# A change to a kernel

A Trainium2 kernel in raw Bass. Each change is traced through the code before it is run; then its result is given, and at the end why.

## The inputs

From the reference program:

~~~python
kernel_name = 'mk_conv_attn_hybrid_d2_conv_nhwc512_r2_369eb1'
~~~

The reference program's inputs, by name, type and shape:

~~~text
x: float32 [8, 32, 32, 256]
L0_conv_w_qkv: float32 [256, 768]
L0_conv_q_gamma: float32 [32]
L0_conv_q_beta: float32 [32]
L0_conv_k_gamma: float32 [32]
L0_conv_k_beta: float32 [32]
L1_attn_w_qkv: float32 [768, 256]
L1_attn_w_agg: float32 [256, 256]
L1_attn_b_agg: float32 [256]
L1_ffn_gate_weight: float32 [1, 256, 8]
L1_ffn_experts: float32 [8, 256, 256]
~~~

## The kernel

This version passes the check below. Parts that the changes do not touch are left out, as marked.

~~~python
import numpy as np
import concourse.bass as bass
from concourse import mybir
from contextlib import ExitStack
from dataclasses import dataclass, field
F32 = mybir.dt.float32
F32R = mybir.dt.float32r
I32 = mybir.dt.int32
U32 = mybir.dt.uint32
ALU = mybir.AluOpType
ACT = mybir.ActivationFunctionType
AX = mybir.AxisListType
P = 128
B = 8
N = 1024
C = 256
T = N // P
CH = C // P
H = 8
DH = C // H
HG = P // DH
G = H // HG
E = 8
M = N // E
GROUP = C // 32
BANK = 512
QB = 256
NQB = N // QB
BLOCK_UNITS = T
UNITS = G * NQB * BLOCK_UNITS
PAIRS = UNITS // 2
BLOCK_PAIRS = BLOCK_UNITS // 2
SINKHORN_ITERS = 8
LN_EPS = 1e-5
CLIP = 1e-6
PICKED = 6
LOOKAHEAD = 4
TILES = 2
PROBS = 4
DIRECT = 1
MAX_ROW = 3 * DH
RSQRT_SEED = 0x5F3759DF
SAFE_SCORE = 64.0
GROUPS = ((0, 4), (4, 7), (7, B))
def spread(steps, slots):
    rests = sum(x[1] for x in steps if x[0] == "rest")
    share = sum(WORK[x[0]] for x in steps if x[0] != "rest") / (slots - rests) or 1.0
    done, out = 0.0, [[] for _ in range(slots)]
    for x in steps:
        if x[0] == "rest":
            done += x[1]
        else:
            out[min(int(done + 1e-6), slots - 1)].append(x)
            done += WORK[x[0]] / share
    return out
def order(attend, front, store):
    store_part = {"agg", "store_stats", "store_rows", "z2T", "gate"}
    attend_part = {"resid"}
    steps = [("agg", 0), ("agg", 1), ("agg", 2), ("agg", 3), ("xT", 0, 0), ("xT", 0, 1), ("rest", 0.5),
             ("store_stats", 0), ("xT", 1, 0), ("agg", 4), ("xT", 1, 1), ("agg", 5), ("x_stats",), ("agg", 6),
             ("gmean",), ("agg", 7), ("store_rows", 0), ("gvar",), ("store_rows", 1), ("store_stats", 1),
             ("z2T", 0), ("store_rows", 2), ("z2T", 1), ("store_rows", 3), ("z2T", 2), ("rest", 1), ("z2T", 3),
             ("gate", 0), ("rest", 1), ("xn", 0), ("xn", 1), ("rest", 2), ("qk0", 0), ("store_rows", 4),
             ("gate", 1), ("z2T", 4), ("v0", 0), ("store_rows", 5), ("qk0", 1), ("gate", 2), ("store_rows", 6),
             ("gate", 3), ("v0", 1), ("store_rows", 7), ("z2T", 5), ("z2T", 6), ("gate", 4), ("qk0", 2), ("z2T", 7),
             ("gate", 5), ("x_sum",), ("v0", 2), ("gate", 6), ("resid", 0), ("qk0", 3), ("gate", 7), ("resid", 1),
             ("v0", 3), ("head_stats", 0), ("qk0", 4), ("v0", 4), ("resid", 2), ("qk0", 5), ("resid", 3), ("v0", 5),
             ("qk0", 6), ("resid", 4), ("v0", 6), ("qk0", 7), ("head_scale", 0), ("resid", 5), ("v0", 7),
             ("head_scale", 1), ("head_stats", 1), ("rest", 1), ("resid", 6), ("resid", 7), ("sumv",), ("qT", 0, 0),
             ("qT", 1, 0), ("head_scale", 2), ("head_scale", 3), ("rest", 3), ("qT", 0, 1), ("qT", 1, 1), ("dots",),
             ("rest", 1), ("lin", 0), ("lin", 1), ("lin", 2), ("lin", 3), ("front_stats", 0), ("lin", 4),
             ("lin", 5), ("lin", 6), ("lin", 7), ("rest", 1), ("front_stats", 1), ("front_rows", 0),
             ("front_rows", 1), ("front_rows", 2), ("rest", 1), ("front_rows", 3), ("rest", 1), ("zT", 0, 0),
             ("zT", 1, 0), ("proj", 0, 0), ("front_rows", 4), ("front_rows", 5), ("proj", 1, 0), ("square", 0, 0),
             ("proj", 2, 0), ("front_rows", 6), ("norms", 0, 0), ("square", 1, 0), ("proj", 3, 0),
             ("front_rows", 7), ("norms", 1, 0), ("square", 2, 0), ("zT", 0, 1), ("zT", 1, 1), ("norms", 2, 0),
             ("square", 3, 0), ("proj", 0, 1), ("proj", 1, 1), ("norms", 3, 0), ("square", 0, 1), ("v", 0),
             ("norms", 0, 1), ("square", 1, 1), ("v", 1), ("norms", 1, 1), ("proj", 2, 1), ("v", 2),
             ("square", 2, 1), ("proj", 3, 1), ("norms", 2, 1), ("square", 3, 1), ("v", 3), ("norms", 3, 1),
             ("rest", 2)]
    wanted = {"store": store, "attend": attend, "front": front, "rest": attend and front}
    part = {k: "store" for k in store_part} | {k: "attend" for k in attend_part} | {"rest": "rest"}
    return [x for x in steps if wanted[part.get(x[0], "front")]]
@dataclass(eq=False)
class Routing:
    groups: tuple
    def __post_init__(self):
        self.duos = [(g, e, tuple(range(b, min(b + TILES, stop)))) for g, (first, stop) in enumerate(self.groups)
                     for e in range(E) for b in range(first, stop, TILES)]
        self.duos_per_expert = [-(-(stop - first) // TILES) for first, stop in self.groups]
    def size(self, g):
        return self.groups[g][1] - self.groups[g][0]
    def scaled(self, g, it):
        return 5 * it + g * (5 * SINKHORN_ITERS + 1)
    def topped(self, g):
        return g * 3 * (M // 8)
    def same_batches_before(self, d):
        g, e, _ = self.duos[d]
        return d - self.duos_per_expert[g] if e else None
    def sinkhorn(self, g, first=0, stop=SINKHORN_ITERS):
        return [(kind, g, it) for it in range(first, stop) for kind in ("sums", "col_scale", "row_sums", "row_scale")]
    def selection(self, g):
        return [("rank", g)] + [("top", g, r, k) for r in range(M // 8) for k in range(3)] + [("lists", g), ("choose", g)]
    def experts(self, *groups):
        mine = [d for d, (g, _, _) in enumerate(self.duos) if g in groups]
        steps = [("pick", d) for d in mine[:LOOKAHEAD]]
        for i, d in enumerate(mine):
            steps.append(("turn", d))
            if i:
                steps += [("expert", d - 1), ("put", d - 1)]
            steps += [("pick", x) for x in mine[i + LOOKAHEAD:i + LOOKAHEAD + 1]]
        return steps + [("expert", mine[-1]), ("put", mine[-1])]
WORK = {"agg": 1.1, "store_stats": 0.5, "store_rows": 0.22, "z2T": 0.4, "gate": 0.4, "xT": 0.6, "x_stats": 0.4,
        "gmean": 0.3, "gvar": 0.21, "xn": 0.8, "x_sum": 0.2, "resid": 0.0, "qk0": 1.8, "v0": 0.9,
        "head_stats": 0.28, "head_scale": 0.8, "sumv": 0.9, "dots": 3.5, "qT": 0.5, "lin": 1.1, "front_stats": 0.5,
        "front_rows": 0.1, "zT": 0.9, "proj": 1.8, "v": 1.8, "square": 0, "norms": 0.5, "bound_rows": 0.5,
        "bound": 0.3}
BANKLESS = {"store_stats", "store_rows", "front_stats", "front_rows", "x_stats", "xn", "x_sum", "resid", "head_stats",
            "head_scale", "square", "bound_rows", "col_scale", "row_sums", "row_scale", "top", "pick", "put"}
def bank_uses(slots):
    return {s: k for k, s in enumerate(s for slot in slots for s in slot if s[1][0] not in BANKLESS)}
def hybrid_kernel(nc, x, w0, q_gamma, q_beta, k_gamma, k_beta, w1, wagg, bagg, wgate, wexp, out):
    tokens = nc.dram_tensor("tokens_scratch", (B * N, 2 * C), F32).ap()
    logits_d = nc.dram_tensor("logits_scratch", (B, P, T * E), F32).ap()
# ... lines 125 to 128 left out
    with ExitStack() as ctx:
        def sb(name, shape, dt=F32):
            return ctx.enter_context(nc.sbuf_tensor(name, shape, dt))
# ... lines 132 to 152 left out
def build_setup(nc, env):
# ... lines 154 to 156 left out
    with ExitStack() as ctx:
        def sem(name):
            return ctx.enter_context(nc.semaphore(name))
        w1_nat = ctx.enter_context(nc.sbuf_tensor("w1_nat", [P, 6, C], F32))
        wagg_nat = ctx.enter_context(nc.sbuf_tensor("wagg_nat", [P, CH, C], F32))
        bagg_row = ctx.enter_context(nc.sbuf_tensor("bagg_row", [1, C], F32))
        head_sum = ctx.enter_context(nc.sbuf_tensor("head_sum", [P, CH, 2 * H], F32))
        turned = [ctx.enter_context(nc.psum_tensor(f"turned{i}", [P, BANK], F32)) for i in range(5)]
# ... lines 165 to 169 left out
        def _(sp):
            sp.dma_start(w1_nat[:, :, :], env["w1"].rearrange("(c p) n -> p c n", p=P)).then_inc(to_turn_in, 16)
            sp.dma_start(wagg_nat[:, :, :], env["wagg"].rearrange("(c p) n -> p c n", p=P)).then_inc(to_turn_in, 16)
            sp.dma_start(w0_sb[:, :, :], env["w0"].rearrange("(c p) n -> p c n", p=P)).then_inc(w0_in, 16)
            sp.dma_start(env["x_sb"][:, :, :], env["x_v"][0, :, :, :]).then_inc(x_in, 16)
            sp.wait_ge(x_in, 16)
        @block.scalar
        def _(act):
            act.dma_start(bagg_row[:, :], env["bagg"].rearrange("(a n) -> a n", a=1)).then_inc(bias_in, 16)
            act.dma_start(gate_w[:, :, :], env["wgate"][0, :, :].rearrange("(c p) n -> p c n", p=P)).then_inc(small_in, 16)
            for col, v in enumerate(("q_gamma", "q_beta", "k_gamma", "k_beta")):
                for r in range(HG):
                    act.dma_start(gb[DH * r:DH * (r + 1), col:col + 1],
                                  env[v].rearrange("(n a) -> n a", a=1)).then_inc(small_in, 16)
            act.wait_ge(small_in, 16 * (1 + 4 * HG))
# ... lines 185 to 246 left out
    def __init__(self, engine, done):
        self.engine, self.done, self.count = engine, done, 0
    def __call__(self, instruction):
        instruction.then_inc(self.done, 1)
        self.count += 1
        self.engine.wait_ge(self.done, self.count)
def rsqrt(pool, link, v, y, half):
    link(pool.tensor_scalar(y.bitcast(I32), v.bitcast(I32), -0.5, float(RSQRT_SEED), ALU.mult, ALU.add))
    for _ in range(3):
        link(pool.tensor_tensor(half, y, y, ALU.mult))
        link(pool.tensor_tensor(half, half, v, ALU.mult))
        link(pool.tensor_scalar(half, half, -0.5, 1.5, ALU.mult, ALU.add))
        link(pool.tensor_tensor(y, y, half, ALU.mult))
def build_attention(nc, ctx, env):
    def sb(name, shape, dt=F32):
        return ctx.enter_context(nc.sbuf_tensor(name, shape, dt))
# ... lines 263 to 269 left out
    rows = sb("rows", [P, T, C])
# ... lines 271 to 320 left out
    score_ps = [ctx.enter_context(nc.psum_tensor(f"scores{i}", [P, HG * QB], F32)) for i in range(2)]
    acc_ps = [ctx.enter_context(nc.psum_tensor(f"acc{i}", [P, BANK], F32)) for i in range(2)]
    shared_ps = [ctx.enter_context(nc.psum_tensor(f"shared{i}", [P, BANK], F32)) for i in range(2)]
# ... lines 324 to 330 left out
    sems = {n: ctx.enter_context(nc.semaphore(n)) for n in names}
    nums = sorted(s.num for s in sems.values())
    assert nums == list(range(nums[0], nums[-1] + 1))
    picked_in, scattered = ([[ctx.enter_context(nc.semaphore(f"{n}{again}_{i}")) for i in range(PICKED)]
# ... lines 335 to 337 left out
    def ended():
        nc.all_engine_barrier()
        nc.gpsimd.sem_clear(range(nums[0], nums[-1] + 1))
        nc.all_engine_barrier()
    ended()
    routing = Routing(GROUPS)
    segments = [Segment(front=0)] + [Segment(attend=b, front=b + 1 if b + 1 < B else None, store=b - 1 if b else None)
                                     for b in range(B)] + [Segment(store=B - 1, last=True)]
    add_routing(routing, segments)
    build_segments(nc, env, segments, routing, first_x_loaded=True, shifted_by_max=False)
    ended()
    needs_shift = nc.values_load(shifted[0:1, 0:1], min_val=0, max_val=1)
    with nc.If(needs_shift > 0):
# ... lines 351 to 358 left out
        routing = Routing(((0, B),))
        steps = routing.sinkhorn(0) + routing.selection(0) + routing.experts(0)
        build_segments(nc, env, [Segment(chains=[(0, 1, steps)])], routing, first_x_loaded=False, shifted_by_max=True)
        ended()
def copy_group(sp, env, g):
    hi, lo, query_stack, key_stack, s = (env[k] for k in ("hi", "lo", "query_stack", "key_stack", "sems"))
    for r in range(HG):
        h, src = HG * g + r, slice(DH * r, DH * (r + 1))
        for quarter, q_part, k_part in ((0, hi, hi), (1, hi, lo), (2, lo, hi)):
            dst = slice(DH * quarter, DH * (quarter + 1))
            sp.dma_start(query_stack[dst, h, :].bitcast(F32), q_part[src, 2 * g, :]) \
              .then_inc(s[f"group_copied{g}"], 16)
            sp.dma_start(key_stack[dst, h, :].bitcast(F32), k_part[src, 2 * g + 1, :]) \
              .then_inc(s[f"group_copied{g}"], 16)
STACK_DMAS = 6 * HG * 16
def build_shift(nc, env):
# ... lines 375 to 377 left out
    TILES = HG * T * 2
    USES = TILES + 1
    def full(eng, k):
        eng.wait_ge(s[f"full{k % 2}"], k // 2 + 1)
        return shared_ps[k % 2]
    with nc.Block() as block:
        @block.sync
        def _(sp):
            copy_group(sp, env, 1)
            sp.dma_start(key_stack[MAX_ROW:MAX_ROW + 1, :, :].bitcast(F32).rearrange("p h (c n) -> p (h c) n", n=P),
                         ones[MAX_ROW:MAX_ROW + 1, :].unsqueeze(1).to_broadcast([1, H * N // P, P])) \
              .then_inc(s["one_row_in"], 16)
            sp.wait_ge(s["one_row_in"], 16)
            for g in range(G):
                k = g * USES + TILES
                sp.wait_ge(s[f"read{k % 2}"], k // 2 + 1)
                sp.dma_start(query_stack[MAX_ROW:MAX_ROW + 1, HG * g:HG * (g + 1), :].bitcast(F32),
                             max_rows[:, :]).then_inc(s[f"max_row_in{g}"], 16)
                sp.wait_ge(s[f"max_row_in{g}"], 16)
        @block.tensor
        def _(pe):
            pe.wait_ge(s["group_copied1"], STACK_DMAS)
            for g in range(G):
                for n in range(USES):
                    k = g * USES + n
                    r, qt, kh = n // (2 * T), n // 2 % T, n % 2
                    if k >= 2:
                        pe.wait_ge(s[f"read{k % 2}"], k // 2)
                    if n < TILES:
                        last = pe.matmul(shared_ps[k % 2][:, :],
                                         query_stack[0:MAX_ROW, HG * g + r, P * qt:P * (qt + 1)],
                                         key_stack[0:MAX_ROW, HG * g + r, BANK * kh:BANK * (kh + 1)],
                                         start=True, stop=True)
                    else:
                        pe.wait_ge(s["maxima_ready"], g + 1)
                        last = pe.transpose(shared_ps[k % 2][0:HG * T, 0:P], max1[:, :], ident[:, :])
                    last.then_inc(s[f"full{k % 2}"], 1)
        @block.vector
        def _(dve):
            for g in range(G):
                for n in range(USES):
                    k = g * USES + n
                    if n < TILES:
                        ps = full(dve, k)
                        dve.tensor_reduce(max2[:, n // 2, n % 2:n % 2 + 1], ps[:, :], AX.X, ALU.max) \
                           .then_inc(s[f"read{k % 2}"], 1)
                        continue
                    for j in (k - 2, k - 1):
                        dve.wait_ge(s[f"read{j % 2}"], j // 2 + 1)
                    dve.tensor_reduce(max1[:, :], max2[:, :, :], AX.X, ALU.max).then_inc(s["maxima_ready"], 1)
        @block.scalar
        def _(act):
            for g in range(G):
                k = g * USES + TILES
                if g:
                    act.wait_ge(s["max_row_in0"], 16)
                ps = full(act, k)
                act.activation(max_rows.bitcast(F32R), ps[0:HG * T, 0:P], ACT.Copy, scale=-1.0) \
                   .then_inc(s[f"read{k % 2}"], 1)
        @block.gpsimd
        def _(pool):
            for g in range(G):
                pool.wait_ge(s[f"max_row_in{g}"], 16)
@dataclass(eq=False)
class Segment:
    front: object = None
    attend: object = None
    store: object = None
    last: bool = False
    fronts: int = 0
    attends: int = 0
    stores: int = 0
    scaled_before: int = 0
    scaled_last_before: int = 0
    pool_quarters: int = 0
    chains: list = field(default_factory=list)
    tail_slots: int = 1
    earlier_front: object = None
    def has(self, part):
        return {"front": self.front, "attend": self.attend, "store": self.store}[part] is not None
    @property
    def groups(self):
        return self.attends + self.has("attend")
@dataclass(eq=False)
class Slot:
    pair: object
    steps: list
    @property
    def halves(self):
        middle = (len(self.steps) + 1) // 2
        return self.steps[:middle], self.steps[middle:]
def add_routing(routing, segments):
    plan = {5: [(0, PAIRS, routing.sinkhorn(0))],
            6: [(0, PAIRS, routing.selection(0))],
            7: [(16.5, 22, routing.sinkhorn(1)), (22, PAIRS, routing.selection(1)), (6, PAIRS, routing.experts(0))],
            8: [(0, 20, routing.experts(1)), (9, 13, routing.sinkhorn(2)), (13, 24, routing.selection(2)),
                (25, 40, routing.experts(2))]}
    for k, chains in plan.items():
        segments[k + 1].chains = chains
    segments[-1].tail_slots = 40
def merged(slots, chains):
    placed = [(k + i / len(slot), 0, x) for k, slot in enumerate(slots) for i, x in enumerate(slot)]
    for n, (first, stop, steps) in enumerate(chains):
        placed += [(first + (stop - first) * i / len(steps), n + 1, x) for i, x in enumerate(steps)]
    out = [[] for _ in slots]
    for at, _, x in sorted(placed, key=lambda p: p[:2]):
        out[int(at)].append(x)
    return out
def lay_out(segments, shifted_by_max):
    fronts = attends = stores = scaled = scaled_last = 0
    earlier_front = None
    plan = []
    for seg in segments:
        seg.fronts, seg.attends, seg.stores = fronts, attends, stores
        seg.scaled_before, seg.scaled_last_before = scaled, scaled_last
        seg.earlier_front = earlier_front
        seg.pool_quarters = 3 if seg.has("attend") else 2
        steps = order(seg.has("attend"), seg.has("front"), seg.has("store"))
        if shifted_by_max:
            steps = [x for x in steps if x[0] not in ("square", "norms")]
        elif seg.last:
            steps = [("bound_rows",), *steps, ("bound",)]
        dealt = (PAIRS if seg.has("front") else PAIRS // 2) if seg.has("attend") else 1
        dealt = spread(steps, dealt) + [[]] * (PAIRS - dealt if seg.has("attend") else seg.tail_slots - 1)
        for k, slot in enumerate(merged(dealt, seg.chains)):
            plan.append(Slot(PAIRS * attends + k if seg.has("attend") else None, [(seg, x) for x in slot]))
        if seg.has("front"):
            fronts += 1
            scaled += seg.pool_quarters
            scaled_last += 4 - seg.pool_quarters
            earlier_front = seg
        attends += seg.has("attend")
        stores += seg.has("store")
    return plan
def build_segments(nc, env, segments, routing, first_x_loaded, shifted_by_max):
    s = env["sems"]
    plan = lay_out(segments, shifted_by_max)
    stack = slice(0, MAX_ROW + shifted_by_max)
    pairs = sum(slot.pair is not None for slot in plan)
    units = 2 * pairs
    use = bank_uses([slot.steps for slot in plan])
    (key_stack, query_stack, hi, lo, v_all, x_sb, chan, rows, lin_out, resid, attn_T, probs, squares,
     qT, z2T, qk0, dots_sb, sumv_sb, x_sum, bn6, bn_x, mv, mv_x, small, ss, hr, hh, ln_v, ln_r, ln_h, ln_b,
     prob_sum, acc_sb, head_ones, norm_sq, norm_max, pair_max, bound, shifted, logits_sb, score_ps, acc_ps,
     shared_ps) = (env[k] for k in (
        "key_stack query_stack hi lo v_all x_sb chan rows lin_out resid attn_T probs squares "
        "qT z2T qk0 dots_sb sumv_sb x_sum bn6 bn_x mv mv_x small ss hr hh ln_v ln_r ln_h ln_b "
        "prob_sum acc_sb head_ones norm_sq norm_max pair_max bound shifted logits_sb score_ps acc_ps "
        "shared_ps").split())
    ident, ones, gn_mean, head_mask, w0_sb, w1T, waggT, bias, gate_w, gb = (env[k] for k in (
        "ident ones gn_mean head_mask w0_sb w1T waggT bias gate_w gb").split())
    (gates, col, col_r, row, row_r, slot_token, slot_gate, work, picked, picked_T, best, best_f, best_i, lists,
     from_first, chosen_f, expert_w, flip, first_token_f, tokens, out_rows) = (env[k] for k in (
        "gates col col_r row row_r slot_token slot_gate work picked picked_T best best_f best_i lists from_first "
        "chosen_f expert_w flip first_token_f tokens out_rows").split())
    squared_order = [x[1:] for x in order(True, True, True) if x[0] == "square"]
    x_preloaded = int(first_x_loaded)
    all_fronts = sum(seg.has("front") for seg in segments)
    all_attends = sum(seg.has("attend") for seg in segments)
    all_stores = sum(seg.has("store") for seg in segments)
    added = T - 1 - DIRECT
    last_front = next((seg for seg in reversed(segments) if seg.has("front")), None)
    store_of = {seg.store: seg for seg in segments if seg.has("store") and not shifted_by_max}
    home = {x: seg for slot in plan for seg, x in slot.steps if routing}
    def bank(seg, step):
        k = use[seg, step]
        return shared_ps[k % 2], k % 2, k // 2
    def await_full(eng, seg, *step):
        ps, i, nth = bank(seg, step)
        eng.wait_ge(s[f"full{i}"], nth + 1)
        return ps
    def read(instruction, seg, *step):
        instruction.then_inc(s[f"read{bank(seg, step)[1]}"], 1)
    def await_read(eng, seg, *step):
        _, i, nth = bank(seg, step)
        eng.wait_ge(s[f"read{i}"], nth + 1)
    def await_count(eng, name, count):
        if count:
            eng.wait_ge(s[name], count)
    picked_in, scattered = (env[k][shifted_by_max] for k in ("picked_in", "scattered"))
    def group_gates(g):
        return gates[:, routing.groups[g][0]:routing.groups[g][1]]
    def gates_by_tile(g):
        return work[:, 0:T * E * routing.size(g)].rearrange("p (t k b e) -> p t k b e", t=T // 2, k=2, e=E)
    def picked_before(d):
        return 16 * sum(len(routing.duos[n][2]) for n in range((d - 1) % PICKED, d, PICKED))
    def await_scattered(eng, d):
        eng.wait_ge(scattered[d % PICKED], picked_before(d + 1))
    def await_tiles_free(eng):
        if last_front:
            for t in range(T - 2, T):
                await_read(eng, last_front, "lin", t)
            for k in range(T // 2 - 2, T // 2):
                await_read(eng, last_front, "v", k)
    def await_hi_free(eng):
        await_count(eng, "group_copied0", STACK_DMAS * all_fronts)
    def scale_heads(eng, seg, quarter):
        for t in range(T // 4 * quarter, T // 4 * (quarter + 1)):
            await_read(eng, seg, "qk0", t)
            view = qk0[:, t, :].rearrange("p (h d) -> p h d", d=DH)
            last = eng.tensor_tensor(view, view, hr[:, t, :].unsqueeze(2).to_broadcast([P, 2 * H, DH]), ALU.mult)
        return last
    with nc.Block() as block:
        @block.sync
        def _(sp):
# ... lines 583 to 587 left out
            for n, seg in enumerate(segments):
                if seg.has("attend"):
                    await_count(sp, "weighed", UNITS * seg.attends)
                    if seg.earlier_front:
                        for h in range(2):
# ... lines 593 to 599 left out
                if routing and not seg.has("front") and (seg.has("attend") or not all_attends):
                    await_count(sp, "group_copied1", STACK_DMAS * all_attends)
                    sp.dma_start(expert_w, env["wexp"].rearrange("e (c p) o -> p e c o", p=P)) \
                      .then_inc(s["expert_w_in"], 16)
                if seg.has("store"):
# ... lines 605 to 612 left out
                    for h in range(2):
                        part = slice(T // 2 * h, T // 2 * (h + 1))
                        sp.wait_ge(s["z2_ready"], T * seg.stores + part.stop)
                        sp.dma_start(env["tok_v"][seg.store, :, part, C:2 * C], rows[:, part, :]) \
                          .then_inc(s[f"z_out{h}"], 16)
                    if shifted_by_max:
                        for t in range(T - 2, T):
                            await_read(sp, seg, "gate", t)
                        sp.dma_start(env["logits_d"][seg.store, :, :], logits_sb[:, :]).then_inc(s["logits_out"], 16)
                if seg.has("front"):
# ... lines 623 to 632 left out
                    copy_group(sp, env, 0)
            await_count(sp, "x_loaded", 16 * (all_fronts - x_preloaded))
            await_count(sp, "group_copied0", STACK_DMAS * all_fronts)
            await_count(sp, "group_copied1", STACK_DMAS * all_attends)
            await_count(sp, "v_copied1", 16 * all_attends)
            await_count(sp, "tokens_out", 64 * all_stores)
            await_count(sp, "z_out0", 16 * all_stores)
            await_count(sp, "z_out1", 16 * all_stores)
            await_count(sp, "logits_out", 16 * all_stores if shifted_by_max else 0)
            await_count(sp, "expert_w_in", 16 if routing else 0)
            await_count(sp, "gates_in", 16 if routing and not all_attends else 0)
        @block.tensor
        def _(pe):
            def front_of(a):
                return next((seg for seg in segments if seg.has("front")
                             and seg.fronts == a - 1 + segments[0].has("front")), None)
            def scores(u):
                a, g, qb, kt = u // UNITS, u % UNITS // (NQB * T), u // T % NQB, u % T
                if u % UNITS == 0:
                    await_count(pe, "group_copied0", STACK_DMAS * (a + segments[0].has("front")) if all_fronts else 0)
                if u % UNITS == UNITS // 2:
                    pe.wait_ge(s["group_copied1"], STACK_DMAS * (a + 1))
# ... lines 655 to 682 left out
            def total(blk):
                pe.wait_ge(s["summed"], 2 * added * (blk + 1))
                for r in range(HG):
                    last = pe.matmul(acc_ps[blk % 2][DH * r:DH * (r + 1), QB:2 * QB], ones[:, 0:DH],
                                     prob_sum[:, QB * r:QB * (r + 1)], start=False, stop=True,
                                     skip_group_check=True, tile_position=(0, DH * r))
                last.then_inc(s["blocks_done"], 1)
            def transposes(ps, *blocks):
                for j, m in enumerate(blocks):
                    last = pe.transpose(ps[:, P * j:P * (j + 1)], m, ident[:, :])
                return last
            def product(out, pairs):
                for j, (stationary, moving) in enumerate(pairs):
                    last = pe.matmul(out, stationary, moving, start=j == 0, stop=j == len(pairs) - 1)
                return last
            def step(seg, st):
# ... lines 699 to 706 left out
                if kind == "agg":
                    pe.wait_ge(s["attn_ready"], G * NQB * seg.stores + NQB * (G - 1) + at[0] // (QB // P) + 1)
                    last = product(ps[:, 0:C], [(attn_T[:, c, tok[at[0]]], waggT[:, c, :]) for c in range(CH)])
                elif kind == "z2T":
                    pe.wait_ge(s["z2_ready"], T * seg.stores + at[0] + 1)
                    last = transposes(ps, *(rows[:, at[0], half[c]] for c in range(CH)))
                elif kind == "gate":
                    await_read(pe, seg, "z2T", at[0])
                    last = product(ps[:, 0:E], [(z2T[:, c, tok[at[0]]], gate_w[:, c, :]) for c in range(CH)])
                elif kind == "xT":
                    c, h = at
                    await_count(pe, "x_loaded", 16 * (seg.fronts + 1 - x_preloaded))
                    last = transposes(ps, *(x_sb[:, 4 * h + j, half[c]] for j in range(4)))
                elif kind == "gmean":
# ... lines 721 to 774 left out
                    last = pe.transpose(ps[0:1, 0:P], bound[:, 0:1], ident[:, :])
                elif kind == "sums":
                    g, it = at
                    if it:
                        pe.wait_ge(s["scaled"], routing.scaled(g, it))
                    elif store_of:
                        for t in range(T - 2, T):
                            await_read(pe, store_of[routing.groups[g][1] - 1], "gate", t)
                    else:
                        pe.wait_ge(s["gates_in"], 16)
                    last = product(ps[:, 0:T * E * routing.size(g)],
                                   [(ones[:, :], group_gates(g).rearrange("p b t e -> p (b t e)"))])
                elif kind == "rank":
                    g, = at
                    many = 2 * E * routing.size(g)
                    pe.wait_ge(s["scaled"], routing.scaled(g, SINKHORN_ITERS) + 1)
                    for t in range(T // 2):
                        last = pe.transpose(ps[0:many, P * t:P * (t + 1)],
                                            gates_by_tile(g)[:, t].rearrange("p k b e -> p (k b e)"), ident[:, :])
                elif kind == "lists":
                    g, = at
                    many = 2 * E * routing.size(g)
                    pe.wait_ge(s["topped"], routing.topped(g + 1))
                    for n, m in enumerate((best_f, best)):
                        last = pe.transpose(ps[:, many * n:many * (n + 1)], m[0:many, :], ident[0:many, 0:many])
                elif kind == "choose":
                    g, = at
                    many = E * routing.size(g)
                    await_read(pe, seg, "lists", g)
                    for n in range(2):
                        last = product(ps[:, many * n:many * (n + 1)],
                                       [(flip[:, :], lists[:, many * (2 * n + 1):many * (2 * n + 2)])])
                elif kind == "turn":
                    d, = at
                    pe.wait_ge(picked_in[d % PICKED], picked_before(d + 1))
                    for c in range(CH):
                        for j in range(len(routing.duos[d][2])):
                            n = TILES * c + j
                            last = pe.transpose(ps[:, P * n:P * (n + 1)],
                                                picked[d % PICKED][:, j, C + P * c:C + P * (c + 1)], ident[:, :])
                elif kind == "expert":
                    d, = at
                    _, e, batches = routing.duos[d]
                    await_read(pe, home["turn", d], "turn", d)
                    pe.wait_ge(s["expert_w_in"], 16)
                    for j in range(len(batches)):
                        last = product(ps[:, C * j:C * (j + 1)],
                                       [(picked_T[:, d % 2, c, P * j:P * (j + 1)], expert_w[:, e, c, :])
                                        for c in range(CH)])
                last.then_inc(s[f"full{i}"], 1)
            for n, slot in enumerate(plan):
                k = slot.pair
                if k == 0:
                    scores(0)
                    scores(1)
                if k is not None:
                    for u in (2 * k + 2, 2 * k + 3) if k + 1 < pairs else ():
                        scores(u)
                elif units and n and plan[n - 1].pair == pairs - 1:
                    total(units // T - 1)
                first, second = slot.halves
                for st in first:
                    step(*st)
                if k is not None:
                    if k and k % BLOCK_PAIRS == 0:
                        total(k // BLOCK_PAIRS - 1)
                    weigh(2 * k)
                    weigh(2 * k + 1)
                for st in second:
                    step(*st)
        @block.scalar
        def _(act):
            def layer_norm(src, t, moments):
                act.wait_ge(s["row_r_ready"], moments + t // (T // 2) + 1)
                return act.activation(rows[:, t, :], src[:, t, :], ACT.Identity,
                                      bias=ln_b[:, t:t + 1], scale=ln_r[:, t:t + 1])
            def step(seg, st):
                kind, *at = st
                stored = 2 * (seg.fronts + seg.stores)
                if kind == "store_rows":
                    layer_norm(resid, at[0], stored).then_inc(s["z2_ready"], 1)
                elif kind == "front_rows":
                    layer_norm(lin_out, at[0], stored + 2 * seg.has("store")).then_inc(s["z_ready"], 1)
                if kind == "z2T":
                    ps = await_full(act, seg, *st)
                    if at[0] == 0:
                        await_count(act, "group_copied1", STACK_DMAS * seg.groups)
                    read(act.activation(z2T[:, :, P * at[0]:P * (at[0] + 1)],
                                        ps[:, 0:C].rearrange("p (c n) -> p c n", c=CH), ACT.Copy), seg, *st)
                elif kind in ("xT", "zT"):
                    c, h = at
                    ps = await_full(act, seg, *st)
                    read(act.activation(chan[:, c, BANK * h:BANK * (h + 1)], ps[:, :], ACT.Copy), seg, *st)
                elif kind == "qk0":
                    if at[0] == 0:
                        await_count(act, "group_copied0", STACK_DMAS * seg.fronts)
                        await_count(act, "group_copied1", STACK_DMAS * seg.groups)
                        await_count(act, "v_copied1", 16 * seg.groups)
                    ps = await_full(act, seg, *st)
                    read(act.activation(qk0[:, at[0], :], ps[:, :], ACT.Copy), seg, *st)
                elif kind == "v0":
                    t = at[0]
                    await_read(act, seg, "qk0", t)
                    await_count(act, "squares_summed", max(T * seg.fronts + t - 1, 0))
                    if t % (T // 2) == 0:
                        await_count(act, f"z_out{t // (T // 2)}", 16 * (seg.stores + seg.has("store")))
                    act.activation(squares[:, t % 2, :], qk0[:, t, :], ACT.Square).then_inc(s["squared"], 1)
                    ps = await_full(act, seg, *st)
                    read(act.activation(rows[:, t, :], ps[:, 0:C], ACT.Copy), seg, *st)
                elif kind == "qT":
                    c, h = at
                    ps = await_full(act, seg, *st)
                    read(act.activation(qT[:, c, BANK * h:BANK * (h + 1)], ps[:, :], ACT.Identity,
                                        bias=gb[:, 1:2], scale=gb[:, 0:1]), seg, *st)
                elif kind == "proj":
                    j, h = at
                    ps = await_full(act, seg, *st)
                    act.activation(hi[:, j, BANK * h:BANK * (h + 1)].bitcast(F32R), ps[:, :], ACT.Copy) \
                       .then_inc(s["hi_ready"], 1)
                elif kind == "square":
                    j, h = at
                    n = squared_order.index(tuple(at))
                    act.wait_ge(s["hi_ready"], len(squared_order) * seg.fronts + 4 * h + j + 1)
                    if n:
                        await_full(act, seg, "norms", *squared_order[n - 1])
                    elif seg.earlier_front:
                        await_full(act, seg.earlier_front, "norms", *squared_order[-1])
                    act.activation(norm_sq[:, :], hi[:, j, BANK * h:BANK * (h + 1)], ACT.Square) \
                       .then_inc(s["norm_squared"], 1)
                elif kind == "v":
                    ps = await_full(act, seg, *st)
                    if at[0] == 0 and seg.has("attend"):
                        act.wait_ge(s["weighed"], UNITS * seg.attends + UNITS // 2)
                    read(act.activation(v_all[:, 0:G + 1:G, 2 * at[0]:2 * at[0] + 2, :],
                                        ps[:, :].rearrange("p (t g n) -> p g t n", t=2, g=G), ACT.Copy), seg, *st)
                elif kind == "rank":
                    many = 2 * E * routing.size(at[0])
                    ps = await_full(act, seg, *st)
                    read(act.activation(work[0:many, :], ps[0:many, :], ACT.Copy), seg, *st)
                elif kind == "turn":
                    d, = at
                    ps = await_full(act, seg, *st)
                    if d == 0:
                        await_hi_free(act)
                    if d >= 2:
                        await_full(act, home["expert", d - 2], "expert", d - 2)
                    many = len(routing.duos[d][2])
                    read(act.activation(picked_T[:, d % 2, :, 0:P * many],
                                        ps[:, :].rearrange("p (c n) -> p c n", c=CH)[:, :, 0:P * many], ACT.Copy),
                         seg, *st)
            def copy_acc(blk):
                act.wait_ge(s["blocks_done"], blk + 1)
                await_count(act, "attn_ready", blk)
                act.activation(acc_sb[:, :], acc_ps[blk % 2][:, :], ACT.Copy) \
                   .then_inc(s["acc_copied"], 1)
            def exponential(u):
                act.wait_ge(s["scores_ready"], u + 1)
                if u >= PROBS:
                    v = u - PROBS
                    act.wait_ge(s["weighed"], v + 1)
                    act.wait_ge(s["summed"], 2 * (added * (v // T) + min(max(v % T, 1), added)))
                act.activation(probs[:, u % PROBS, :], score_ps[u % 2][:, :], ACT.Exp, scale=DH ** -0.5) \
                   .then_inc(s["exp_done"], 1)
            for n, slot in enumerate(plan):
                k = slot.pair
                if k == 0:
                    exponential(0)
                    exponential(1)
                first, second = slot.halves
                if k is not None and k + 1 < pairs:
                    exponential(2 * k + 2)
                elif units and n and plan[n - 1].pair == pairs - 1:
                    copy_acc(units // T - 1)
                for st in first:
                    step(*st)
                if k is not None and k + 1 < pairs:
# ... lines 951 to 956 left out
        def _(pool):
            link = Chain(pool, s["pool_done"])
            def divide(blk):
                a, g, qb = blk // (G * NQB), blk % (G * NQB) // NQB, blk % NQB
                pool.wait_ge(s["recip_ready"], blk + 1)
                if a and blk % (G * NQB) == 0:
                    storing = next(seg for seg in segments if seg.has("store") and seg.stores == a - 1)
                    for t in range(T - 2, T):
                        await_read(pool, storing, "agg", t)
                pool.tensor_tensor(attn_T[:, g, QB * qb:QB * (qb + 1)], acc_sb[:, 0:QB],
                                   acc_sb[:, QB:2 * QB], ALU.mult).then_inc(s["attn_ready"], 1)
            def negative_product(out, a, b):
                link(pool.tensor_tensor(out, a, b, ALU.mult))
                link(pool.tensor_scalar(out, out, -1.0, None, ALU.mult))
            def row_deviations(h, n):
                part = slice(T // 2 * h, T // 2 * (h + 1))
                pool.wait_ge(s["moments_ready"], n + 1)
                link(pool.tensor_scalar(ln_v[:, part], mv[:, part, 1], LN_EPS, None, ALU.add))
                rsqrt(pool, link, ln_v[:, part], ln_r[:, part], ln_h[:, part])
                negative_product(ln_b[:, part], mv[:, part, 0], ln_r[:, part])
                pool.sem_inc(s["row_r_ready"], 1)
            def step(seg, st):
                kind, *at = st
                stored = 2 * (seg.fronts + seg.stores)
                if kind == "store_stats":
                    row_deviations(at[0], stored + at[0])
# ... lines 983 to 988 left out
                elif kind == "resid":
                    if at[0] == 0:
                        if seg.has("store"):
                            pool.wait_ge(s["tokens_out"], 64 * (seg.stores + 1))
                            pool.wait_ge(s["z2_ready"], T * (seg.stores + 1))
                        if seg.earlier_front:
                            for t in range(T - 2, T):
# ... lines 996 to 1005 left out
                elif kind == "pick":
# ... lines 1007 to 1013 left out
                    if d == PICKED - 1:
                        await_count(pool, "v_copied1", 16 * all_attends)
                    stores = sum(x.has("store") and x.store < routing.groups[g][1] for x in segments)
                    await_count(pool, "tokens_out", 64 * stores)
                    for h in range(2):
                        await_count(pool, f"z_out{h}", 16 * stores)
                    if d >= PICKED:
                        await_scattered(pool, d - PICKED)
# ... lines 1022 to 1025 left out
                elif kind == "put":
# ... lines 1027 to 1031 left out
                    for j, b in enumerate(batches):
                        pool.indirect_dma_start(out_rows[:, :],
                                                bass.IndirectOffsetOnAxis(ap=slot_token[:, e, b:b + 1], axis=0),
                                                picked[d % PICKED][:, j, 0:C], None) \
                            .then_inc(scattered[d % PICKED], 16)
            for n, slot in enumerate(plan):
                k = slot.pair
                if units and k is None and n and plan[n - 1].pair == pairs - 1:
                    divide(units // T - 1)
                for st in slot.steps:
# ... lines 1042 to 1047 left out
        def _(dve):
            link = Chain(dve, s["dve_done"])
            def statistics(src, t):
                dve.bn_stats(bn6[:, t, :], src[:, t, :]).then_inc(s["stats_ready"], 1)
            def add_tokens(seg, st, target, source):
                kind, t = st
                ps = await_full(dve, seg, *st)
                read(dve.tensor_tensor(target[:, t, :], ps[:, 0:C], source[:, t, :], ALU.add), seg, *st)
                if t % (T // 2):
                    await_read(dve, seg, kind, t - 1)
                    statistics(target, t - 1)
            def moments(seg, kind, src, h, n):
                part = range(T // 2 * h, T // 2 * (h + 1))
                await_read(dve, seg, kind, part.stop - 1)
                statistics(src, part.stop - 1)
                dve.wait_ge(s["stats_ready"], T // 2 * (n + 1))
                for t in part:
                    last = dve.bn_aggr(mv[:, t, :], bn6[:, t, :])
                last.then_inc(s["moments_ready"], 1)
            def step(seg, st):
                kind, *at = st
                stored = 2 * (seg.fronts + seg.stores)
                if kind == "agg":
                    if at[0] == 0:
                        dve.wait_ge(s["resid_ready"], T * (seg.stores + 1))
                    add_tokens(seg, st, resid, resid)
                elif kind == "store_stats":
# ... lines 1075 to 1108 left out
                elif kind == "x_sum":
                    dve.wait_ge(s["channel_r_ready"], seg.fronts + 1)
                    await_count(dve, "group_copied1", STACK_DMAS * seg.groups)
                    link(dve.scalar_tensor_tensor(out=small[:, 7, :], in0=small[:, 2, :], scalar=float(N),
                                                  in1=small[:, 5, :], op0=ALU.mult, op1=ALU.mult))
# ... lines 1114 to 1159 left out
                elif kind == "sums":
                    g, it = at
                    ps = await_full(dve, seg, *st)
                    read(dve.tensor_reduce(of(g, col), ps[:, 0:T * E * routing.size(g)].rearrange(
                        "p (b t e) -> p b e t", t=T, e=E), AX.X, ALU.add), seg, *st)
                elif kind == "col_scale":
                    g, it = at
                    await_read(dve, seg, "sums", g, it)
                    dve.reciprocal(of(g, col_r), of(g, col)).then_inc(s["scaled"], 1)
                    dve.wait_ge(s["scaled"], routing.scaled(g, it) + 1)
                    dve.tensor_tensor(group_gates(g), group_gates(g), of(g, col_r).unsqueeze(2).to_broadcast(
                        [P, routing.size(g), T, E]), ALU.mult).then_inc(s["scaled"], 1)
                elif kind == "row_sums":
                    g, it = at
                    dve.wait_ge(s["scaled"], routing.scaled(g, it) + 2)
                    dve.tensor_reduce(of(g, row), group_gates(g), AX.X, ALU.add).then_inc(s["scaled"], 1)
                    dve.wait_ge(s["scaled"], routing.scaled(g, it) + 3)
                    dve.reciprocal(of(g, row_r), of(g, row)).then_inc(s["scaled"], 1)
                elif kind == "row_scale":
                    g, it = at
                    dve.wait_ge(s["scaled"], routing.scaled(g, it) + 4)
                    shares = of(g, row_r).unsqueeze(3).to_broadcast([P, routing.size(g), T, E])
                    if it < SINKHORN_ITERS - 1:
                        dve.tensor_tensor(group_gates(g), group_gates(g), shares, ALU.mult).then_inc(s["scaled"], 1)
                        return
# ... lines 1185 to 1210 left out
                elif kind == "choose":
                    g, = at
                    (first, stop), many = routing.groups[g], E * routing.size(g)
                    await_read(dve, seg, "lists", g)
                    ps = await_full(dve, seg, *st)
                    token, gate = lists[:, 0:many], lists[:, 2 * many:3 * many]
                    other_token, other_gate = ps[:, 0:many], ps[:, many:2 * many]
                    by_batch = lambda m: m.rearrange("p (b e) -> p b e", e=E)
                    dve.tensor_tensor(slot_gate[:, :, first:stop].rearrange("p e b -> p b e"), by_batch(gate),
                                      by_batch(other_gate), ALU.max)
                    dve.tensor_tensor(from_first[:, 0:many], gate, other_gate, ALU.is_ge)
# ... lines 1222 to 1228 left out
                    link(dve.tensor_scalar(mine, mine, 0.0, N - 1.0, ALU.max, ALU.min))
                    dve.tensor_tensor(slot_token[:, :, first:stop].rearrange("p e b -> p b e"), by_batch(mine),
                                      first_token_f[:, first:stop].unsqueeze(2).to_broadcast(
                                          [P, routing.size(g), E]), ALU.add).then_inc(s["chosen"], 1)
                elif kind == "expert":
# ... lines 1234 to 1258 left out
            def of(g, m):
                return m[:, routing.groups[g][0]:routing.groups[g][1]]
            def invert(blk):
                dve.wait_ge(s["acc_copied"], blk + 1)
                dve.reciprocal(acc_sb[:, QB:2 * QB], acc_sb[:, QB:2 * QB]).then_inc(s["recip_ready"], 1)
            def add_up(u):
# ... lines 1265 to 1270 left out
                for h in range(2):
# ... lines 1272 to 1274 left out
                    dve.tensor_tensor(total[:, part], probs[:, (u - 1) % PROBS, part] if kt == 1 else total[:, part],
                                      probs[:, u % PROBS, part], ALU.add).then_inc(s["summed"], 1)
            for n, slot in enumerate(plan):
                k = slot.pair
                first, second = slot.halves
                if units and k is None and n and plan[n - 1].pair == pairs - 1:
                    invert(units // T - 1)
                for st in first:
                    step(*st)
                if k is not None:
# ... lines 1285 to 1290 left out
_INS = ['x', 'L0_conv_w_qkv', 'L0_conv_q_gamma', 'L0_conv_q_beta', 'L0_conv_k_gamma', 'L0_conv_k_beta',
        'L1_attn_w_qkv', 'L1_attn_w_agg', 'L1_attn_b_agg', 'L1_ffn_gate_weight', 'L1_ffn_experts']
_OUTS = [((8, 32, 32, 256), 'float32')]
def kernel(**inputs):
# ... lines 1295 to 1300 left out
    for name in _INS:
        a = _np.ascontiguousarray(inputs[name])
        arrays[f"in_{name}_dram"] = a
        args.append(nc.dram_tensor(f"in_{name}_dram", a.shape, _mybir.dt.from_np(a.dtype), kind="ExternalInput").ap())
    for i, (shape, dtype) in enumerate(_OUTS):
        dt = _mybir.dt.from_np(_np.dtype(dtype))
        args.append(nc.dram_tensor(f"out_{i}_dram", shape, dt, kind="ExternalOutput").ap())
# ... lines 1308 to 1311 left out
~~~

## The check

Each version is built for the chip and then run in the instruction-level simulator with its race detector on. The run must end, and the outputs must be finite and agree with the reference within bounds. A version can fail by a data race, a semaphore race, a deadlock, NaN or inf, wrong values, a read of memory that it has not written, or a refusal by the build. The simulator fills memory that was never written with NaN and refuses most reads of bytes that still belong to an earlier tile. The race detector takes semaphore waits and drains, with what follows from them, as order. Queue order serves between TensorE's matmuls and transposes, except in the row-tile case below; on another engine it does not order a compute instruction's write after an earlier compute instruction's read, whatever the distance. It also counts as data races, when nothing orders them, two engines on one PSUM bank and 32-partition quadrant, reads included; two matmuls from different row tiles of one tiling mode into one bank and quadrant; and two Pool instructions in which different Q7 cores both read or both write the same 16 partitions, the cores being counted from each operand's start partition. A wait on an engine's compute instruction covers its earlier compute instructions. Most reads of SBUF or PSUM bytes last written under another tensor's name are refused, padding included.

## Change 1, to the kernel above

~~~diff
--- before.py
+++ after.py
@@ -41,7 +41,7 @@
 MAX_ROW = 3 * DH
 RSQRT_SEED = 0x5F3759DF
 SAFE_SCORE = 64.0
-GROUPS = ((0, 4), (4, 7), (7, B))
+GROUPS = ((0, 5), (5, B))
 def spread(steps, slots):
     rests = sum(x[1] for x in steps if x[0] == "rest")
     share = sum(WORK[x[0]] for x in steps if x[0] != "rest") / (slots - rests) or 1.0
@@ -466,12 +466,15 @@
     def halves(self):
         middle = (len(self.steps) + 1) // 2
         return self.steps[:middle], self.steps[middle:]
+def spaced(routing, g, first, apart):
+    return [(first + apart * it, first + apart * it + 0.5 * apart, routing.sinkhorn(g, it, it + 1))
+            for it in range(SINKHORN_ITERS)]
 def add_routing(routing, segments):
-    plan = {5: [(0, PAIRS, routing.sinkhorn(0))],
-            6: [(0, PAIRS, routing.selection(0))],
-            7: [(16.5, 22, routing.sinkhorn(1)), (22, PAIRS, routing.selection(1)), (6, PAIRS, routing.experts(0))],
-            8: [(0, 20, routing.experts(1)), (9, 13, routing.sinkhorn(2)), (13, 24, routing.selection(2)),
-                (25, 40, routing.experts(2))]}
+    plan = {5: spaced(routing, 0, 18, 1.7),
+            6: [(0.5, PAIRS, routing.selection(0))],
+            7: [(4, PAIRS, routing.experts(0)[:72])],
+            8: [(0, 26, routing.experts(0)[72:]), *spaced(routing, 1, 10, 0.7), (15, 26, routing.selection(1)),
+                (27, 40, routing.experts(1))]}
     for k, chains in plan.items():
         segments[k + 1].chains = chains
     segments[-1].tail_slots = 40
@@ -852,6 +855,8 @@
                 kind, *at = st
                 stored = 2 * (seg.fronts + seg.stores)
                 if kind == "store_rows":
+                    if at[0] % (T // 2) == 0:
+                        await_count(act, f"z_out{at[0] // (T // 2)}", 16 * seg.stores)
                     layer_norm(resid, at[0], stored).then_inc(s["z2_ready"], 1)
                 elif kind == "front_rows":
                     layer_norm(lin_out, at[0], stored + 2 * seg.has("store")).then_inc(s["z_ready"], 1)
~~~

### Trace

1. Hunks, in order.
   - `GROUPS` becomes `((0, 5), (5, B))`. It alters group sizes (5 and 3), `duos`, `duos_per_expert`, the column slices of `gates`, `col`, `row`, `slot_gate` and `slot_token`, and the PSUM widths.
   - `spaced` is new: eight short chains, one per Sinkhorn iteration.
   - `add_routing` has new placements. `experts(0)` is cut at step 72 between `segments[8]` and `segments[9]`, and group 1 runs wholly in `segments[9]`.
   - ACT `store_rows` gains a wait on `z_out0`/`z_out1` for `16 * seg.stores`.

2. Sizes. For g=0, `sums` writes `T * E * 5` = 320 of 512 columns. `rank` has many = 80, giving 4 transposes of 128 columns and output partitions 0:80. `lists` writes 2·80 = 160 columns, and `choose` reads `lists` up to column 320. Are the buffers wide enough? Their allocations are left out, but the fallback builds `Routing(((0, B),))` over the same env with size 8, needing 512 columns, 128 partitions and 512 list columns. A size of 5 stays below that. The `lists` transpose has 80 input rows, above 64, and `choose` uses full `flip`. No operand changes engine or memory.

3. Duos. Group 0 has batches (0,1),(2,3),(4,) for 8 experts, so d = 0..23 with 3 per expert. Group 1 has (5,6),(7,), so d = 24..39 with 2 per expert. `same_batches_before(3)` = 0 and (23) = 20, both the same batches; (24) has e = 0 and gives None; (26) = 24. `picked_before(d + 1)` sums duo lengths over d%6, d%6+6, ..., d. For d=8 that is d=2 (length 1) and d=8 (length 1), so 32. A new pick in a slot follows `await_scattered(pool, d - PICKED)`, so no later increment can stand in for an earlier one. `turn` for a single-batch duo writes n=0 and n=2 only, and ACT copies `0:P * many` = 128 columns of each half. Only written bytes are read.

4. Does `sums` (0,0) now wait for a gate that PE issues later? It waits on `store_of[4]`, which is `segments[6]` (attend 5, store 4). Plan key 5 places it in that same segment at slot 18. In `spread`, the rests total 14.5 and the work is 94.63, so share = 94.63/17.5 ≈ 5.41. Work before `("gate", 7)` is about 32.6, or 6.0 slots; adding rests 0.5+1+1+2 puts it at slot 10. Slot 10 precedes 18, so PE has issued gate 7 first. Gate writes for batches 5 and later land in other `gates` columns, outside `group_gates(0)`.

5. Sinkhorn placement in `segments[6]`. Iteration 0 falls at 18, 18.21, 18.43 and 18.64; iteration 4 starts at 24.8; iteration 7 starts at 29.9 and ends with a step at 30.54, inside 32 slots. The `scaled` counts are 5 per iteration, 6 in the last, and `rank` waits 41. Group 1 starts from 41 by `routing.scaled(1, 0)`. Execution order stays group 0, then group 1, so the targets match. Selection 0 starts in the next segment.

6. Group 1 in `segments[9]`. Store 7's steps are all in slot 0 and `sums` (1,0) is at 10. Iteration 7 gives 14.9, 14.9875, 15.075 and 15.1625, while `selection(1)` starts at 15.0. So `rank` is placed before the last `row_sums` and `row_scale`. Is that a cycle? PE stops at `pe.wait_ge(s["scaled"], routing.scaled(g, SINKHORN_ITERS) + 1)`, and ACT stops at the full of `rank`. DVE must reach `row_scale` without either. Its waits there are `scaled` +2, +3 and +4, all its own increments, after reading `sums` 7, which PE issued at 14.9.

7. What stands between on DVE? The expert chain has 24 steps over 26 slots, at 14.08 and 15.167, and the second falls after 15.1625. The first `top` is at 15 + 11/51 = 15.216, also later. The printed reader of `rank` is ACT, and the printed DVE branches show none for it; some DVE branches are left out. On the printed lines DVE completes `row_scale`, PE proceeds, and the inversion costs only time. `choose` falls before 26, and group 1's picks begin at 27. The last expert step is near 39.8, inside the 40 tail slots.

8. The cut of `experts(0)`. Four picks, then `turn 0, pick 4`, then four steps per i starting at 6 + 4(i-1). For i=17 that is 70: `turn 17` at 70, `expert 16` at 71, `put 16` at 72. So `put 16` and `expert 17` are in `segments[9]`, away from `expert 16` and `turn 17`. Does a lookup by `seg` miss? PE `expert` uses `await_read(pe, home["turn", d], "turn", d)`, and ACT uses `home["expert", d - 2]`. Both find the other segment. Each step's own bank is looked up under the segment that holds it. Pool `put` lines 1027-1031, which must wait for the expert result, are left out, and so is the DVE expert body. That remains an unseen risk, not a finding.

9. Early starts in `segments[8]`. Pick 0 moves from slot 6 to 4, waiting `tokens_out` 64·5 and `z_out` 16·5, for stores up to batch 4, done two segments earlier. Pick 5 waits `v_copied1` for all attends at about slot 7.5. SP's left-out copy follows `weighed` of the preceding attend, and nothing printed ties it to later Pool work. `turn 0` keeps `await_hi_free`, and `expert` keeps `expert_w_in`.

10. Which order did the moved picks give? Group 1's picks formerly made Pool wait `z_out` 16·7 at the head of `segments[9]`, before `store_stats` and thus before ACT's `store_rows`. With them gone, nothing else would hold ACT's write of `rows` for store 7 behind the DMA that reads `rows` for store 6, since `v0` with its wait is absent there. The new hunk waits `z_out0` ≥ 112 at t=0 and `z_out1` ≥ 112 at t=4 (seg.stores = 7), which restores it on the writing engine. The `resid` half is held by `pool.wait_ge(s["tokens_out"], 64 * (seg.stores + 1))` in `segments[8]`.

11. Can the new wait hang or be met wrongly? For store 0 the target is 0 and is skipped. For store k it needs the DMAs of store k-1, issued in SP's previous segment after `z2_ready`, independent of the present store. The next increment to the same semaphore is issued only after the rows this wait guards, so only the earlier DMAs can reach the count. The Trainium skill's DMA page asks for the full multiple of 16 per DMA, and this target is one.

12. Experts(0) against selection(1): `slot_gate` and `slot_token` are sliced `first:stop` = 5:8, while the picks and puts of group 0 use columns 0:5. `work` and `lists` of group 0 were consumed before `chosen`, so their reuse comes after.

13. Weighing. No printed line gives a cycle, an unordered access or a width overrun. The riskiest new access is ACT's rewrite of `rows` in `segments[9]`, closed by `await_count(act, f"z_out{at[0] // (T // 2)}", 16 * seg.stores)`. The remaining doubt is the unseen `put` body across the cut at 72. The forecast is a pass.

Verdict before the run: it passes the check (chance of passing: 83 in 100).

### Result

The version passed the check.

## Why change 1 passed

A near version failed with a data race:

~~~text
RaceCondition: Single-core race (core 0)
WRITE(rows) without proper synchronization with prior op READ(rows) that updates z_out0 to 112, but this WRITE only waited on z_out0 >= 96. The prior op is SDMA packets on HWDGE queue of SP (qSPDynamicHW) engines 0,1,2,3,4,5,6,7,8,9,10,11,12,13,14,15 (#444 on engine 0).
Prior Instruction I-776 :  SP DMACopy wait:S[z2_ready]>=52 out=[dt.float32@tokens_scratch_set+3145984:[[512, 128], [65536, 4], [1, 256]]] in=[dt.float32@rows_set:[[2048, 128], [256, 4], [1, 256]]] queue=qSPDynamicHW mode=Copy oob_is_err=True cce_op=AluOpType.bypass single_packet=False ant_dge_precooked=True  update:S[z_out0]+=16
[cut]
~~~

From that version to this one:

~~~diff
--- before.py
+++ after.py
@@ -856,4 +856,6 @@
                 stored = 2 * (seg.fronts + seg.stores)
                 if kind == "store_rows":
+                    if at[0] % (T // 2) == 0:
+                        await_count(act, f"z_out{at[0] // (T // 2)}", 16 * seg.stores)
                     layer_norm(resid, at[0], stored).then_inc(s["z2_ready"], 1)
                 elif kind == "front_rows":
~~~

The weak place is `rows` in `segments[9]`. ACT's `store_rows` rewrites it for store 7 while SP's DMA for store 6 may still be reading it.

The near version's message names that DMA. I-776 waits `z2_ready` >= 52 = 8·6 + 4, so it is store 6, first half. It raises `z_out0` to 112, but the write was covered only to 96. The 96 is the `v0` wait in `segments[7]`, 16·(5 + 1). `segments[8]` and `segments[9]` have no front, hence no later `v0`.

In the starting kernel a pick held this. `(0, 20, routing.experts(1))` put group 1's first pick at slot 0 of `segments[9]`. It waited `16 * stores` = 112 on Pool ahead of `store_stats`, and ACT's `layer_norm` waits on `row_r_ready` from there. The change moves group 1's picks to slot 27. The group 0 picks left in `segments[9]` ask for only 80.

The line `await_count(act, f"z_out{at[0] // (T // 2)}", 16 * seg.stores)` asks 16·7 = 112 before tiles 0 and 4, so each half has its own wait on the writing engine.

The deciding rule comes from the check and the message: a compute instruction's write after a DMA's read needs that DMA's completion to follow from the semaphore waits or drains before it. The Trainium skill's DMA page likewise makes the completion semaphore the ordering, at its full multiple of 16.

On a chip. No chip run of this version is shown, and a pass in the simulator leaves that open.

The trace in hindsight. The forecast was right. Step 10 decided it: it found the lost Pool wait and the `z_out` >= 112 that replaces it, which is what the near version's message shows missing.

Step 2 is false in "`choose` reads `lists` up to column 320": there `many` is 8·5 = 40, and the last slice ends at 4·40 = 160. "512 list columns" is false too: at size 8 it is 4·64 = 256. The fit still holds, 160 against 256.

Step 8 left the `put` body, the DVE `expert` body and the cut at 72 open, step 7 rested partly on unprinted DVE branches, and step 9 on SP's unprinted copy. The pass settles those doubts for the simulator.

To carry over. When a schedule change moves steps whose waits also hold back another engine through a chain, list those waits with their counts. For each buffer they protected, check that the next writer still reaches the count of the last DMA that reads it, above all in tail segments where other waiting steps are absent.
